# A change to a kernel

A Trainium2 kernel in raw Bass. Each change is traced through the code before it is run; then its result is given, and at the end why.

## The inputs

From the reference program:

~~~python
kernel_name = 'mk_rec_standalone_d1_rec_r8_08f6ec'
~~~

The reference program's inputs, by name, type and shape:

~~~text
r_z: int32 [4096, 48]
L0_rec_w1: float32 [512, 2304]
L0_rec_b1: float32 [512]
L0_rec_g1: float32 [512]
L0_rec_be1: float32 [512]
L0_rec_m1: float32 [512]
L0_rec_v1: float32 [512]
L0_rec_w2: float32 [256, 512]
L0_rec_b2: float32 [256]
L0_rec_g2: float32 [256]
L0_rec_be2: float32 [256]
L0_rec_m2: float32 [256]
L0_rec_v2: float32 [256]
L0_rec_rw1: float32 [2, 256, 256]
L0_rec_rb1: float32 [2, 256]
L0_rec_rg1: float32 [2, 256]
L0_rec_rbe1: float32 [2, 256]
L0_rec_rm1: float32 [2, 256]
L0_rec_rv1: float32 [2, 256]
L0_rec_rw2: float32 [2, 256, 256]
L0_rec_rb2: float32 [2, 256]
L0_rec_rg2: float32 [2, 256]
L0_rec_rbe2: float32 [2, 256]
L0_rec_rm2: float32 [2, 256]
L0_rec_rv2: float32 [2, 256]
L0_rec_wout: float32 [1, 256]
L0_rec_bout: float32 [1]
~~~

## The kernel

This version passes the check below.

~~~python
from contextlib import ExitStack
import concourse.bass as bass
from concourse import mybir
ALU = mybir.AluOpType
ACT = mybir.ActivationFunctionType
F32 = mybir.dt.float32
F32R = mybir.dt.float32r
I32 = mybir.dt.int32
P = 128
B, N, C = 4096, 48, 48
HD1, HD2, BLOCKS = 512, 256, 2
EPS = 1e-5
TB = 512
TILES = B // TB
NG, CG = 8, 16
GROUPS, CGROUPS = N // NG, C // CG
CHUNKS = GROUPS * CGROUPS
M1, M2 = HD1 // P, HD2 // P
SLOTS = 9
CHUNKS_PER_STAGE = 3
assert CHUNKS % SLOTS == 0
BN_COLS = M1 + M2 + BLOCKS * 2 * M2
BN_FC1, BN_FC2 = 0, M1
V_B, V_G, V_BE, V_M, V_V = range(5)
DENSE_CHUNKS = M1 + BLOCKS * 2 * M2
def bn_res(i, half):
    return M1 + M2 + (2 * i + half) * M2
def w_res(i, half):
    return M1 + (2 * i + half) * M2
def mlp_kernel(nc, z_t, w1_t, dense_t, bn_vectors, wout_t, bout, categories, y):
    with ExitStack() as ctx:
        def sb(name, shape, dt=F32):
            return ctx.enter_context(nc.sbuf_tensor(name, shape, dt))
        def psum(name):
            return ctx.enter_context(nc.psum_tensor(name, [P, TB], F32))
        def sem(name):
            return ctx.enter_context(nc.semaphore(name))
        w1_raw = sb("w1_raw", [P, CHUNKS, HD1])
        w1_hi = sb("w1_hi", [P, CHUNKS, HD1], F32R)
        w1_lo = sb("w1_lo", [P, CHUNKS, HD1], F32R)
        dense_w = sb("dense_w", [P, DENSE_CHUNKS, HD2])
        ones = sb("ones", [P, 1])
        cats = sb("cats", [P, CGROUPS])
        vectors = sb("vectors", [P, 5, BN_COLS])
        wout = sb("wout", [P, M2])
        bout_sb = sb("bout_sb", [1, 1])
        bn_scale = sb("bn_scale", [P, BN_COLS])
        bn_shift = sb("bn_shift", [P, BN_COLS])
        bn_tmp = sb("bn_tmp", [P, 4, BN_COLS])
        z_bc = sb("z_bc", [P, GROUPS, TB], I32)
        onehot = sb("onehot", [P, SLOTS, TB], F32R)
        h1 = sb("h1", [P, M1, TB])
        x = [sb(f"x{i}", [P, M2, TB]) for i in range(BLOCKS + 1)]
        hid = [sb(f"hid{i}", [P, M2, TB]) for i in range(BLOCKS)]
        presum = [sb(f"presum{i}", [P, M2, TB]) for i in range(BLOCKS)]
        weighted = sb("weighted", [P, 2, TB])
        y_row = sb("y_row", [1, TB])
        fc1_ps = [psum(f"fc1_ps{m}") for m in range(M1)]
        even_ps = [psum(f"even_ps{m}") for m in range(M2)]
        odd_ps = [psum(f"odd_ps{m}") for m in range(M2)]
        z_in = [sem(f"z_in{g}") for g in range(GROUPS)]
        w1_in = [sem(f"w1_in{k}") for k in range(CHUNKS)]
        small_in = sem("small_in")
        cats_in = sem("cats_in")
        dense_in = sem("dense_in")
        w1_hi_ready = sem("w1_hi_ready")
        w1_lo_ready = sem("w1_lo_ready")
        sqrt_ready = sem("sqrt_ready")
        bn_step = sem("bn_step")
        bn_ready = sem("bn_ready")
        onehot_ready = sem("onehot_ready")
        onehot_used = sem("onehot_used")
        fc1_summed = sem("fc1_summed")
        h1_ready = sem("h1_ready")
        fc2_summed = sem("fc2_summed")
        x_ready = [sem(f"x{i}_ready") for i in range(BLOCKS + 1)]
        first_summed = [sem(f"first_summed{i}") for i in range(BLOCKS)]
        hid_ready = [sem(f"hid{i}_ready") for i in range(BLOCKS)]
        second_summed = [sem(f"second_summed{i}") for i in range(BLOCKS)]
        presum_ready = [sem(f"presum{i}_ready") for i in range(BLOCKS)]
        weighted_step = sem("weighted_step")
        weighted_ready = sem("weighted_ready")
        y_summed = sem("y_summed")
        y_ready = sem("y_ready")
        y_stored = sem("y_stored")
        def z_rows(g, t):
            rows = z_t[g * NG:(g + 1) * NG, bass.ts(t, TB)]
            return rows.partition_broadcast(CG)
        block = ctx.enter_context(nc.Block())
        @block.sync
        def _(sp):
            def load_z(g, t):
                sp.dma_start(z_bc[:, g, :], z_rows(g, t)).then_inc(z_in[g], 16)
            def reload_z(t):
                for g in range(GROUPS):
                    sp.wait_ge(onehot_ready, CHUNKS * (t - 1) + CGROUPS * (g + 1))
                    load_z(g, t)
            def store_y(t):
                sp.wait_ge(y_ready, t + 1)
                sp.dma_start(y[:, bass.ts(t, TB)], y_row[:, :]).then_inc(y_stored, 16)
            sp.dma_start(cats[:, :], categories).then_inc(cats_in, 16)
            for g in range(GROUPS):
                load_z(g, 0)
                for k in range(CGROUPS * g, CGROUPS * (g + 1)):
                    sp.dma_start(w1_raw[:, k, :], w1_t[k]).then_inc(w1_in[k], 16)
            sp.dma_start(vectors[:, :, :], bn_vectors).then_inc(small_in, 16)
            sp.dma_start(wout[:, :], wout_t).then_inc(small_in, 16)
            sp.dma_start(bout_sb[:, :], bout).then_inc(small_in, 16)
            sp.dma_start(dense_w[:, :, :], dense_t).then_inc(dense_in, 16)
            reload_z(1)
            with sp.Fori(2, TILES) as t:
                reload_z(t)
                store_y(t - 2)
            store_y(TILES - 2)
            store_y(TILES - 1)
            sp.wait_ge(y_stored, 16 * TILES)
        @block.tensor
        def _(pe):
            def fc1_chunk(t, k):
                pe.wait_ge(onehot_ready, CHUNKS * t + k + 1)
                for m in range(M1):
                    if k == 0 and not (isinstance(t, int) and t == 0):
                        pe.wait_ge(h1_ready, M1 * (t - 1) + m + 1)
                    cols = slice(m * P, (m + 1) * P)
                    nc.tensor.matmul(fc1_ps[m][:, :], w1_hi[:, k, cols], onehot[:, k % SLOTS, :],
                                     start=(k == 0), stop=False)
                    last = nc.tensor.matmul(fc1_ps[m][:, :], w1_lo[:, k, cols],
                                            onehot[:, k % SLOTS, :],
                                            start=False, stop=(k == CHUNKS - 1))
                    if k == CHUNKS - 1 and m < M1 - 1:
                        last.then_inc(fc1_summed, 1)
                if k == CHUNKS - 1:
                    last.then_inc(fc1_summed, 1)
                else:
                    last.then_inc(onehot_used, 1)
            def small_layer(out_ps, w_chunk, src, k_chunks, summed):
                for m in range(M2):
                    for k in range(k_chunks):
                        last = nc.tensor.matmul(out_ps[m][:, :],
                                                dense_w[:, w_chunk + k, m * P:(m + 1) * P],
                                                src[:, k, :], start=(k == 0),
                                                stop=(k == k_chunks - 1))
                    last.then_inc(summed, 1)
            def stage(s, t):
                if s == 0:
                    pe.wait_ge(h1_ready, M1 * (t + 1))
                    small_layer(even_ps, 0, h1, M1, fc2_summed)
                elif s <= 2 * BLOCKS:
                    i, half = divmod(s - 1, 2)
                    if half == 0:
                        pe.wait_ge(x_ready[i], M2 * (t + 1))
                        if i == 0 and not (isinstance(t, int) and t == 0):
                            pe.wait_ge(y_ready, t)
                        small_layer(odd_ps, w_res(i, 0), x[i], M2, first_summed[i])
                    else:
                        pe.wait_ge(hid_ready[i], M2 * (t + 1))
                        small_layer(even_ps, w_res(i, 1), hid[i], M2, second_summed[i])
                else:
                    pe.wait_ge(weighted_ready, t + 1)
                    nc.tensor.matmul(odd_ps[0][0:1, :], ones[:, 0:1], weighted[:, 1, :],
                                     start=True, stop=True).then_inc(y_summed, 1)
            def tile_step(t):
                for k in range(CHUNKS):
                    fc1_chunk(t, k)
                    if (k + 1) % CHUNKS_PER_STAGE == 0:
                        stage((k + 1) // CHUNKS_PER_STAGE - 1, t - 1)
            for k in range(CHUNKS):
                pe.wait_ge(w1_lo_ready, k + 1)
                fc1_chunk(0, k)
            pe.wait_ge(dense_in, 16)
            with pe.Fori(1, TILES) as t:
                tile_step(t)
            for s in range(2 * BLOCKS + 2):
                stage(s, TILES - 1)
        @block.scalar
        def _(act):
            def norm_relu(out, sums, col):
                return nc.scalar.activation(out, sums, ACT.Relu, bias=bn_shift[:, col:col + 1],
                                            scale=bn_scale[:, col:col + 1])
            def evacuate_fc1(t):
                for m in range(M1):
                    act.wait_ge(fc1_summed, M1 * t + m + 1)
                    norm_relu(h1[:, m, :], fc1_ps[m][:, :], BN_FC1 + m).then_inc(h1_ready, 1)
            def small_layers(t):
                for m in range(M2):
                    act.wait_ge(fc2_summed, M2 * t + m + 1)
                    norm_relu(x[0][:, m, :], even_ps[m][:, :], BN_FC2 + m).then_inc(x_ready[0], 1)
                for i in range(BLOCKS):
                    for m in range(M2):
                        act.wait_ge(first_summed[i], M2 * t + m + 1)
                        norm_relu(hid[i][:, m, :], odd_ps[m][:, :],
                                  bn_res(i, 0) + m).then_inc(hid_ready[i], 1)
                    for m in range(M2):
                        act.wait_ge(presum_ready[i], M2 * t + m + 1)
                        col = bn_res(i, 1) + m
                        nc.scalar.activation(x[i + 1][:, m, :], presum[i][:, m, :], ACT.Relu,
                                             bias=bn_shift[:, col:col + 1]
                                             ).then_inc(x_ready[i + 1], 1)
            def finish_y(t):
                act.wait_ge(y_summed, t + 1)
                if not (isinstance(t, int) and t == 0):
                    act.wait_ge(y_stored, 16 * t)
                nc.scalar.activation(y_row[:, :], odd_ps[0][0:1, :], ACT.Identity,
                                     bias=bout_sb[:, 0:1]).then_inc(y_ready, 1)
            for k in range(CHUNKS):
                act.wait_ge(w1_in[k], 16)
                nc.scalar.activation(w1_hi[:, k, :], w1_raw[:, k, :],
                                     ACT.Copy).then_inc(w1_hi_ready, 1)
            act.wait_ge(bn_step, 1)
            nc.scalar.activation(bn_tmp[:, 1, :], bn_tmp[:, 0, :], ACT.Sqrt).then_inc(sqrt_ready, 1)
            act.wait_ge(bn_ready, 1)
            evacuate_fc1(0)
            with act.Fori(1, TILES) as t:
                small_layers(t - 1)
                evacuate_fc1(t)
                finish_y(t - 1)
            small_layers(TILES - 1)
            finish_y(TILES - 1)
        @block.vector
        def _(dve):
            def make_onehot(t, k):
                g, cg = divmod(k, CGROUPS)
                if cg == 0:
                    dve.wait_ge(z_in[g], 16 * (t + 1))
                first = isinstance(t, int) and t == 0
                if not (first and k < SLOTS):
                    if k < SLOTS - 1 or k >= SLOTS:
                        before = (CHUNKS - 1) * t + k - SLOTS + 1 if k >= SLOTS else \
                            (CHUNKS - 1) * (t - 1) + CHUNKS + k - SLOTS + 1
                        dve.wait_ge(onehot_used, before)
                    else:
                        dve.wait_ge(fc1_summed, M1 * t)
                made = nc.vector.tensor_scalar(onehot[:, k % SLOTS, :], z_bc[:, g, :],
                                               cats[:, cg:cg + 1], None, ALU.is_equal)
                made.then_inc(onehot_ready, 1)
            def split_lo(k):
                dve.wait_ge(w1_in[k], 16)
                dve.wait_ge(w1_hi_ready, k + 1)
                nc.vector.tensor_tensor(w1_lo[:, k, :], w1_raw[:, k, :],
                                        w1_hi[:, k, :].bitcast(F32),
                                        ALU.subtract).then_inc(w1_lo_ready, 1)
            def add_residual(i, t):
                for m in range(M2):
                    dve.wait_ge(second_summed[i], M2 * t + m + 1)
                    col = bn_res(i, 1) + m
                    nc.vector.scalar_tensor_tensor(presum[i][:, m, :], even_ps[m][:, :],
                                                   bn_scale[:, col:col + 1], x[i][:, m, :],
                                                   ALU.mult, ALU.add).then_inc(presum_ready[i], 1)
            def weigh_output(t):
                dve.wait_ge(x_ready[BLOCKS], M2 * t + 1)
                nc.vector.tensor_scalar(weighted[:, 0, :], x[BLOCKS][:, 0, :], wout[:, 0:1], None,
                                        ALU.mult).then_inc(weighted_step, 1)
                dve.wait_ge(x_ready[BLOCKS], M2 * t + 2)
                dve.wait_ge(weighted_step, t + 1)
                nc.vector.scalar_tensor_tensor(weighted[:, 1, :], x[BLOCKS][:, 1, :], wout[:, 1:2],
                                               weighted[:, 0, :], ALU.mult,
                                               ALU.add).then_inc(weighted_ready, 1)
            def fold_batch_norm():
                steps = [0]
                def done(ins):
                    steps[0] += 1
                    ins.then_inc(bn_step, 1)
                    dve.wait_ge(bn_step, steps[0])
                var, root, inv, t3 = (bn_tmp[:, i, :] for i in range(4))
                dve.wait_ge(small_in, 48)
                done(nc.vector.tensor_scalar(var, vectors[:, V_V, :], EPS, None, ALU.add))
                dve.wait_ge(sqrt_ready, 1)
                done(nc.vector.reciprocal(inv, root))
                done(nc.vector.tensor_tensor(t3, inv, inv, ALU.mult))
                done(nc.vector.tensor_tensor(t3, t3, var, ALU.mult))
                done(nc.vector.tensor_scalar(t3, t3, -0.5, 1.5, ALU.mult, ALU.add))
                done(nc.vector.tensor_tensor(inv, inv, t3, ALU.mult))
                done(nc.vector.tensor_tensor(bn_scale[:, :], vectors[:, V_G, :], inv, ALU.mult))
                done(nc.vector.tensor_tensor(t3, vectors[:, V_B, :], vectors[:, V_M, :],
                                             ALU.subtract))
                done(nc.vector.tensor_tensor(t3, t3, bn_scale[:, :], ALU.mult))
                nc.vector.tensor_tensor(bn_shift[:, :], t3, vectors[:, V_BE, :],
                                        ALU.add).then_inc(bn_ready, 1)
            def tile_step(t):
                for k in range(CHUNKS):
                    make_onehot(t, k)
                for i in range(BLOCKS):
                    add_residual(i, t - 1)
                weigh_output(t - 1)
            nc.vector.memset(ones[:, :], 1.0)
            dve.wait_ge(cats_in, 16)
            for k in range(CHUNKS):
                if k == SLOTS:
                    fold_batch_norm()
                make_onehot(0, k)
                split_lo(k)
            with dve.Fori(1, TILES) as t:
                tile_step(t)
            for i in range(BLOCKS):
                add_residual(i, TILES - 1)
            weigh_output(TILES - 1)
def kernel(**inputs):
    import numpy as np
    import concourse.bacc as bacc
    from concourse.bass_utils import run_bass_kernel_spmd
    def get(name):
        return np.asarray(inputs["L0_rec_" + name])
    def columns(v):
        return v.reshape(-1, P).T
    def per_feature(name):
        parts = [columns(get(name + "1")), columns(get(name + "2"))]
        for i in range(BLOCKS):
            parts += [columns(get("r" + name + "1")[i]), columns(get("r" + name + "2")[i])]
        return np.concatenate(parts, axis=1)
    w1 = get("w1").T.reshape(GROUPS, NG, CGROUPS, CG, HD1).transpose(0, 2, 3, 1, 4)
    dense = [get("w2").T.reshape(M1, P, HD2)]
    for i in range(BLOCKS):
        dense += [get("rw1")[i].T.reshape(M2, P, HD2), get("rw2")[i].T.reshape(M2, P, HD2)]
    partition = np.arange(P)[:, None]
    arrays = {
        "z_t": np.asarray(inputs["r_z"]).T,
        "w1_t": w1.reshape(CHUNKS, P, HD1),
        "dense_t": np.concatenate(dense, axis=0).transpose(1, 0, 2),
        "bn_vectors": np.stack([per_feature(n) for n in ("b", "g", "be", "m", "v")], axis=1),
        "wout_t": columns(get("wout").reshape(-1)),
        "bout": get("bout").reshape(1, 1),
        "categories": (partition // NG + CG * np.arange(CGROUPS)[None, :]).astype(np.float32),
    }
    arrays = {name: np.ascontiguousarray(a) for name, a in arrays.items()}
    nc = bacc.Bacc("TRN2", target_bir_lowering=False, num_devices=1)
    args = [nc.dram_tensor(name, a.shape, mybir.dt.from_np(a.dtype), kind="ExternalInput").ap()
            for name, a in arrays.items()]
    out = nc.dram_tensor("y", (1, B), F32, kind="ExternalOutput").ap()
    mlp_kernel(nc, *args, out)
    r = run_bass_kernel_spmd(nc, [arrays], core_ids=[0])
    return r.results[0]["y"].reshape(-1)
~~~

## The check

Each version is built for the chip and then run in the instruction-level simulator with its race detector on. The run must end, and the outputs must be finite and agree with the reference within bounds. A version can fail by a data race, a semaphore race, a deadlock, NaN or inf, wrong values, a read of memory that it has not written, or a refusal by the build. The simulator fills memory that was never written with NaN and refuses most reads of bytes that still belong to an earlier tile.

## Change 1, to the kernel above

~~~diff
--- before.py
+++ after.py
@@ -18,7 +18,10 @@
 M1, M2 = HD1 // P, HD2 // P
 SLOTS = 9
 CHUNKS_PER_STAGE = 3
-assert CHUNKS % SLOTS == 0
+TAIL_START = CHUNKS - CHUNKS_PER_STAGE
+LAST_PARTS = 2
+WARM_UP = 8
+assert CHUNKS % SLOTS == 0 and M1 == 2 * M2
 BN_COLS = M1 + M2 + BLOCKS * 2 * M2
 BN_FC1, BN_FC2 = 0, M1
 V_B, V_G, V_BE, V_M, V_V = range(5)
@@ -39,7 +42,7 @@
         w1_hi = sb("w1_hi", [P, CHUNKS, HD1], F32R)
         w1_lo = sb("w1_lo", [P, CHUNKS, HD1], F32R)
         dense_w = sb("dense_w", [P, DENSE_CHUNKS, HD2])
-        ones = sb("ones", [P, 1])
+        ones = sb("ones", [P, P], F32R)
         cats = sb("cats", [P, CGROUPS])
         vectors = sb("vectors", [P, 5, BN_COLS])
         wout = sb("wout", [P, M2])
@@ -47,6 +50,7 @@
         bn_scale = sb("bn_scale", [P, BN_COLS])
         bn_shift = sb("bn_shift", [P, BN_COLS])
         bn_tmp = sb("bn_tmp", [P, 4, BN_COLS])
+        warm = sb("warm", [P, TB], mybir.dt.bfloat16)
         z_bc = sb("z_bc", [P, GROUPS, TB], I32)
         onehot = sb("onehot", [P, SLOTS, TB], F32R)
         h1 = sb("h1", [P, M1, TB])
@@ -54,15 +58,21 @@
         hid = [sb(f"hid{i}", [P, M2, TB]) for i in range(BLOCKS)]
         presum = [sb(f"presum{i}", [P, M2, TB]) for i in range(BLOCKS)]
         weighted = sb("weighted", [P, 2, TB])
+        weighted_hi = sb("weighted_hi", [P, TB], F32R)
+        weighted_lo = sb("weighted_lo", [P, TB], F32R)
         y_row = sb("y_row", [1, TB])
         fc1_ps = [psum(f"fc1_ps{m}") for m in range(M1)]
         even_ps = [psum(f"even_ps{m}") for m in range(M2)]
         odd_ps = [psum(f"odd_ps{m}") for m in range(M2)]
         z_in = [sem(f"z_in{g}") for g in range(GROUPS)]
         w1_in = [sem(f"w1_in{k}") for k in range(CHUNKS)]
-        small_in = sem("small_in")
+        vectors_in = sem("vectors_in")
+        wout_in = sem("wout_in")
+        bout_in = sem("bout_in")
         cats_in = sem("cats_in")
         dense_in = sem("dense_in")
+        warm_set = sem("warm_set")
+        ones_set = sem("ones_set")
         w1_hi_ready = sem("w1_hi_ready")
         w1_lo_ready = sem("w1_lo_ready")
         sqrt_ready = sem("sqrt_ready")
@@ -78,19 +88,26 @@
         hid_ready = [sem(f"hid{i}_ready") for i in range(BLOCKS)]
         second_summed = [sem(f"second_summed{i}") for i in range(BLOCKS)]
         presum_ready = [sem(f"presum{i}_ready") for i in range(BLOCKS)]
-        weighted_step = sem("weighted_step")
+        weighted_first = sem("weighted_first")
         weighted_ready = sem("weighted_ready")
+        weighted_hi_ready = sem("weighted_hi_ready")
+        weighted_lo_ready = sem("weighted_lo_ready")
         y_summed = sem("y_summed")
         y_ready = sem("y_ready")
         y_stored = sem("y_stored")
-        def z_rows(g, t):
-            rows = z_t[g * NG:(g + 1) * NG, bass.ts(t, TB)]
-            return rows.partition_broadcast(CG)
+        y_row_free = sem("y_row_free")
+        whole = (slice(0, TB), even_ps, odd_ps)
+        half = TB // LAST_PARTS
+        last_parts = [(slice(0, half), even_ps, odd_ps),
+                      (slice(half, TB), fc1_ps[:M2], fc1_ps[M2:])]
+        def is_first(n):
+            return isinstance(n, int) and n == 0
         block = ctx.enter_context(nc.Block())
         @block.sync
         def _(sp):
             def load_z(g, t):
-                sp.dma_start(z_bc[:, g, :], z_rows(g, t)).then_inc(z_in[g], 16)
+                rows = z_t[g * NG:(g + 1) * NG, bass.ts(t, TB)]
+                sp.dma_start(z_bc[:, g, :], rows.partition_broadcast(CG)).then_inc(z_in[g], 16)
             def reload_z(t):
                 for g in range(GROUPS):
                     sp.wait_ge(onehot_ready, CHUNKS * (t - 1) + CGROUPS * (g + 1))
@@ -98,80 +115,126 @@
             def store_y(t):
                 sp.wait_ge(y_ready, t + 1)
                 sp.dma_start(y[:, bass.ts(t, TB)], y_row[:, :]).then_inc(y_stored, 16)
-            sp.dma_start(cats[:, :], categories).then_inc(cats_in, 16)
-            for g in range(GROUPS):
+                sp.wait_ge(y_stored, 16 * (t + 1))
+                sp.sem_inc(y_row_free, 1)
+            sp.sem_inc(y_row_free, 1)
+            load_z(0, 0)
+            for k in range(1, CGROUPS):
+                sp.dma_start(w1_raw[:, k, :], w1_t[k]).then_inc(w1_in[k], 16)
+            sp.dma_start(vectors[:, :, :], bn_vectors).then_inc(vectors_in, 16)
+            sp.dma_start(wout[:, :], wout_t).then_inc(wout_in, 16)
+            sp.dma_start(bout_sb[:, :], bout).then_inc(bout_in, 16)
+            for g in range(1, GROUPS):
                 load_z(g, 0)
                 for k in range(CGROUPS * g, CGROUPS * (g + 1)):
                     sp.dma_start(w1_raw[:, k, :], w1_t[k]).then_inc(w1_in[k], 16)
-            sp.dma_start(vectors[:, :, :], bn_vectors).then_inc(small_in, 16)
-            sp.dma_start(wout[:, :], wout_t).then_inc(small_in, 16)
-            sp.dma_start(bout_sb[:, :], bout).then_inc(small_in, 16)
             sp.dma_start(dense_w[:, :, :], dense_t).then_inc(dense_in, 16)
             reload_z(1)
             with sp.Fori(2, TILES) as t:
                 reload_z(t)
                 store_y(t - 2)
             store_y(TILES - 2)
-            store_y(TILES - 1)
-            sp.wait_ge(y_stored, 16 * TILES)
+            last = TILES - 1
+            for part, (cols, _, _) in enumerate(last_parts):
+                sp.wait_ge(y_ready, last + part + 1)
+                sp.dma_start(y[:, last * TB + cols.start:last * TB + cols.stop],
+                             y_row[:, cols]).then_inc(y_stored, 16)
+            sp.wait_ge(y_stored, 16 * (last + LAST_PARTS))
+        @block.gpsimd
+        def _(pool):
+            nc.gpsimd.memset(warm[:, :], 0.0).then_inc(warm_set, 1)
         @block.tensor
         def _(pe):
+            def fc1_product(m, k):
+                cols = slice(m * P, (m + 1) * P)
+                nc.tensor.matmul(fc1_ps[m][:, :], w1_hi[:, k, cols], onehot[:, k % SLOTS, :],
+                                 start=(k == 0), stop=False)
+                return nc.tensor.matmul(fc1_ps[m][:, :], w1_lo[:, k, cols],
+                                        onehot[:, k % SLOTS, :], start=False,
+                                        stop=(k == CHUNKS - 1))
             def fc1_chunk(t, k):
                 pe.wait_ge(onehot_ready, CHUNKS * t + k + 1)
                 for m in range(M1):
-                    if k == 0 and not (isinstance(t, int) and t == 0):
+                    if k == 0 and not is_first(t):
                         pe.wait_ge(h1_ready, M1 * (t - 1) + m + 1)
-                    cols = slice(m * P, (m + 1) * P)
-                    nc.tensor.matmul(fc1_ps[m][:, :], w1_hi[:, k, cols], onehot[:, k % SLOTS, :],
-                                     start=(k == 0), stop=False)
-                    last = nc.tensor.matmul(fc1_ps[m][:, :], w1_lo[:, k, cols],
-                                            onehot[:, k % SLOTS, :],
-                                            start=False, stop=(k == CHUNKS - 1))
-                    if k == CHUNKS - 1 and m < M1 - 1:
-                        last.then_inc(fc1_summed, 1)
-                if k == CHUNKS - 1:
+                    last = fc1_product(m, k)
+                last.then_inc(onehot_used, 1)
+            def fc1_last_chunks(t):
+                pe.wait_ge(onehot_ready, CHUNKS * (t + 1))
+                for m in range(M1):
+                    for k in range(TAIL_START, CHUNKS):
+                        last = fc1_product(m, k)
                     last.then_inc(fc1_summed, 1)
+            def small_layer(out_ps, cols, w_chunk, src, k_chunks, src_ready, before, summed):
+                for k in range(k_chunks):
+                    pe.wait_ge(src_ready, before + k + 1)
+                    for m in range(M2):
+                        last = nc.tensor.matmul(out_ps[m][:, cols],
+                                                dense_w[:, w_chunk + k, m * P:(m + 1) * P],
+                                                src[:, k, cols], start=(k == 0),
+                                                stop=(k == k_chunks - 1))
+                        if k == k_chunks - 1:
+                            last.then_inc(summed, 1)
+            def fc2(n, h1_before, part):
+                cols, even, _ = part
+                small_layer(even, cols, 0, h1, M1, h1_ready, h1_before, fc2_summed)
+            def block_layer(s, n, part):
+                cols, even, odd = part
+                i, second = divmod(s, 2)
+                if second:
+                    small_layer(even, cols, w_res(i, 1), hid[i], M2, hid_ready[i], M2 * n,
+                                second_summed[i])
                 else:
-                    last.then_inc(onehot_used, 1)
-            def small_layer(out_ps, w_chunk, src, k_chunks, summed):
-                for m in range(M2):
-                    for k in range(k_chunks):
-                        last = nc.tensor.matmul(out_ps[m][:, :],
-                                                dense_w[:, w_chunk + k, m * P:(m + 1) * P],
-                                                src[:, k, :], start=(k == 0),
-                                                stop=(k == k_chunks - 1))
-                    last.then_inc(summed, 1)
+                    if i == 0 and not is_first(n):
+                        pe.wait_ge(y_ready, n)
+                    small_layer(odd, cols, w_res(i, 0), x[i], M2, x_ready[i], M2 * n,
+                                first_summed[i])
+            def sum_y(t):
+                pe.wait_ge(weighted_hi_ready, t + 1)
+                nc.tensor.matmul(odd_ps[0][:, :], ones[:, :], weighted_hi[:, :],
+                                 start=True, stop=False)
+                pe.wait_ge(weighted_lo_ready, t + 1)
+                nc.tensor.matmul(odd_ps[0][:, :], ones[:, :], weighted_lo[:, :],
+                                 start=False, stop=True).then_inc(y_summed, 1)
             def stage(s, t):
                 if s == 0:
-                    pe.wait_ge(h1_ready, M1 * (t + 1))
-                    small_layer(even_ps, 0, h1, M1, fc2_summed)
+                    fc2(t, M1 * t, whole)
                 elif s <= 2 * BLOCKS:
-                    i, half = divmod(s - 1, 2)
-                    if half == 0:
-                        pe.wait_ge(x_ready[i], M2 * (t + 1))
-                        if i == 0 and not (isinstance(t, int) and t == 0):
-                            pe.wait_ge(y_ready, t)
-                        small_layer(odd_ps, w_res(i, 0), x[i], M2, first_summed[i])
-                    else:
-                        pe.wait_ge(hid_ready[i], M2 * (t + 1))
-                        small_layer(even_ps, w_res(i, 1), hid[i], M2, second_summed[i])
+                    block_layer(s - 1, t, whole)
                 else:
-                    pe.wait_ge(weighted_ready, t + 1)
-                    nc.tensor.matmul(odd_ps[0][0:1, :], ones[:, 0:1], weighted[:, 1, :],
-                                     start=True, stop=True).then_inc(y_summed, 1)
+                    sum_y(t)
             def tile_step(t):
-                for k in range(CHUNKS):
+                for k in range(TAIL_START):
                     fc1_chunk(t, k)
                     if (k + 1) % CHUNKS_PER_STAGE == 0:
                         stage((k + 1) // CHUNKS_PER_STAGE - 1, t - 1)
-            for k in range(CHUNKS):
+                fc1_last_chunks(t)
+                stage(2 * BLOCKS + 1, t - 1)
+            pe.wait_ge(warm_set, 1)
+            for _ in range(WARM_UP):
+                nc.tensor.matmul(odd_ps[1][:, :], warm[:, 0:P], warm[:, :], start=True, stop=True)
+            for k in range(TAIL_START):
                 pe.wait_ge(w1_lo_ready, k + 1)
                 fc1_chunk(0, k)
+            pe.wait_ge(w1_lo_ready, CHUNKS)
+            fc1_last_chunks(0)
             pe.wait_ge(dense_in, 16)
+            pe.wait_ge(ones_set, 1)
             with pe.Fori(1, TILES) as t:
                 tile_step(t)
-            for s in range(2 * BLOCKS + 2):
-                stage(s, TILES - 1)
+            last = TILES - 1
+            for part in last_parts:
+                fc2(last, M1 * last, part)
+            for s in range(2 * BLOCKS):
+                for n, part in enumerate(last_parts):
+                    block_layer(s, last if n == 0 else last + n, part)
+            for n, (cols, _, odd) in enumerate(last_parts):
+                for m in range(M2):
+                    pe.wait_ge(x_ready[BLOCKS], M2 * (last + n) + m + 1)
+                    end = nc.tensor.matmul(odd[0][0:1, cols], wout[:, m:m + 1],
+                                           x[BLOCKS][:, m, cols], start=(m == 0),
+                                           stop=(m == M2 - 1))
+                end.then_inc(y_summed, 1)
         @block.scalar
         def _(act):
             def norm_relu(out, sums, col):
@@ -181,27 +244,32 @@
                 for m in range(M1):
                     act.wait_ge(fc1_summed, M1 * t + m + 1)
                     norm_relu(h1[:, m, :], fc1_ps[m][:, :], BN_FC1 + m).then_inc(h1_ready, 1)
-            def small_layers(t):
+            def after_fc2(n, part):
+                cols, even, _ = part
                 for m in range(M2):
-                    act.wait_ge(fc2_summed, M2 * t + m + 1)
-                    norm_relu(x[0][:, m, :], even_ps[m][:, :], BN_FC2 + m).then_inc(x_ready[0], 1)
-                for i in range(BLOCKS):
-                    for m in range(M2):
-                        act.wait_ge(first_summed[i], M2 * t + m + 1)
-                        norm_relu(hid[i][:, m, :], odd_ps[m][:, :],
-                                  bn_res(i, 0) + m).then_inc(hid_ready[i], 1)
-                    for m in range(M2):
-                        act.wait_ge(presum_ready[i], M2 * t + m + 1)
-                        col = bn_res(i, 1) + m
-                        nc.scalar.activation(x[i + 1][:, m, :], presum[i][:, m, :], ACT.Relu,
-                                             bias=bn_shift[:, col:col + 1]
-                                             ).then_inc(x_ready[i + 1], 1)
-            def finish_y(t):
-                act.wait_ge(y_summed, t + 1)
-                if not (isinstance(t, int) and t == 0):
-                    act.wait_ge(y_stored, 16 * t)
-                nc.scalar.activation(y_row[:, :], odd_ps[0][0:1, :], ACT.Identity,
+                    act.wait_ge(fc2_summed, M2 * n + m + 1)
+                    norm_relu(x[0][:, m, cols], even[m][:, cols],
+                              BN_FC2 + m).then_inc(x_ready[0], 1)
+            def after_first(i, n, part):
+                cols, _, odd = part
+                for m in range(M2):
+                    act.wait_ge(first_summed[i], M2 * n + m + 1)
+                    norm_relu(hid[i][:, m, cols], odd[m][:, cols],
+                              bn_res(i, 0) + m).then_inc(hid_ready[i], 1)
+            def after_second(i, n, part):
+                cols = part[0]
+                for m in range(M2):
+                    act.wait_ge(presum_ready[i], M2 * n + m + 1)
+                    col = bn_res(i, 1) + m
+                    nc.scalar.activation(x[i + 1][:, m, cols], presum[i][:, m, cols], ACT.Relu,
+                                         bias=bn_shift[:, col:col + 1]
+                                         ).then_inc(x_ready[i + 1], 1)
+            def finish_y(n, cols, odd):
+                act.wait_ge(y_summed, n + 1)
+                nc.scalar.activation(y_row[:, cols], odd[0][0:1, cols], ACT.Identity,
                                      bias=bout_sb[:, 0:1]).then_inc(y_ready, 1)
+            act.dma_start(w1_raw[:, 0, :], w1_t[0]).then_inc(w1_in[0], 16)
+            act.dma_start(cats[:, :], categories).then_inc(cats_in, 16)
             for k in range(CHUNKS):
                 act.wait_ge(w1_in[k], 16)
                 nc.scalar.activation(w1_hi[:, k, :], w1_raw[:, k, :],
@@ -209,52 +277,73 @@
             act.wait_ge(bn_step, 1)
             nc.scalar.activation(bn_tmp[:, 1, :], bn_tmp[:, 0, :], ACT.Sqrt).then_inc(sqrt_ready, 1)
             act.wait_ge(bn_ready, 1)
+            act.wait_ge(bout_in, 16)
             evacuate_fc1(0)
             with act.Fori(1, TILES) as t:
-                small_layers(t - 1)
+                after_fc2(t - 1, whole)
+                for i in range(BLOCKS):
+                    after_first(i, t - 1, whole)
+                    after_second(i, t - 1, whole)
+                act.wait_ge(weighted_ready, t)
+                nc.scalar.activation(weighted_hi[:, :], weighted[:, 1, :],
+                                     ACT.Copy).then_inc(weighted_hi_ready, 1)
                 evacuate_fc1(t)
-                finish_y(t - 1)
-            small_layers(TILES - 1)
-            finish_y(TILES - 1)
+                act.wait_ge(y_row_free, t)
+                finish_y(t - 1, slice(0, TB), odd_ps)
+            last = TILES - 1
+            for n, part in enumerate(last_parts):
+                after_fc2(last + n, part)
+            for i in range(BLOCKS):
+                for n, part in enumerate(last_parts):
+                    after_first(i, last + n, part)
+                for n, part in enumerate(last_parts):
+                    after_second(i, last + n, part)
+            act.wait_ge(y_row_free, TILES)
+            for n, (cols, _, odd) in enumerate(last_parts):
+                finish_y(last + n, cols, odd)
         @block.vector
         def _(dve):
             def make_onehot(t, k):
                 g, cg = divmod(k, CGROUPS)
                 if cg == 0:
                     dve.wait_ge(z_in[g], 16 * (t + 1))
-                first = isinstance(t, int) and t == 0
-                if not (first and k < SLOTS):
-                    if k < SLOTS - 1 or k >= SLOTS:
-                        before = (CHUNKS - 1) * t + k - SLOTS + 1 if k >= SLOTS else \
-                            (CHUNKS - 1) * (t - 1) + CHUNKS + k - SLOTS + 1
-                        dve.wait_ge(onehot_used, before)
+                if not (is_first(t) and k < SLOTS):
+                    if k >= SLOTS:
+                        dve.wait_ge(onehot_used, TAIL_START * t + k - SLOTS + 1)
+                    elif k + SLOTS < TAIL_START:
+                        dve.wait_ge(onehot_used, TAIL_START * (t - 1) + k + SLOTS + 1)
                     else:
                         dve.wait_ge(fc1_summed, M1 * t)
-                made = nc.vector.tensor_scalar(onehot[:, k % SLOTS, :], z_bc[:, g, :],
-                                               cats[:, cg:cg + 1], None, ALU.is_equal)
-                made.then_inc(onehot_ready, 1)
+                nc.vector.tensor_scalar(onehot[:, k % SLOTS, :], z_bc[:, g, :],
+                                        cats[:, cg:cg + 1], None,
+                                        ALU.is_equal).then_inc(onehot_ready, 1)
             def split_lo(k):
                 dve.wait_ge(w1_in[k], 16)
                 dve.wait_ge(w1_hi_ready, k + 1)
                 nc.vector.tensor_tensor(w1_lo[:, k, :], w1_raw[:, k, :],
                                         w1_hi[:, k, :].bitcast(F32),
                                         ALU.subtract).then_inc(w1_lo_ready, 1)
-            def add_residual(i, t):
+            def add_residual(i, n, part):
+                cols, even, _ = part
                 for m in range(M2):
-                    dve.wait_ge(second_summed[i], M2 * t + m + 1)
+                    dve.wait_ge(second_summed[i], M2 * n + m + 1)
                     col = bn_res(i, 1) + m
-                    nc.vector.scalar_tensor_tensor(presum[i][:, m, :], even_ps[m][:, :],
-                                                   bn_scale[:, col:col + 1], x[i][:, m, :],
+                    nc.vector.scalar_tensor_tensor(presum[i][:, m, cols], even[m][:, cols],
+                                                   bn_scale[:, col:col + 1], x[i][:, m, cols],
                                                    ALU.mult, ALU.add).then_inc(presum_ready[i], 1)
             def weigh_output(t):
                 dve.wait_ge(x_ready[BLOCKS], M2 * t + 1)
                 nc.vector.tensor_scalar(weighted[:, 0, :], x[BLOCKS][:, 0, :], wout[:, 0:1], None,
-                                        ALU.mult).then_inc(weighted_step, 1)
+                                        ALU.mult).then_inc(weighted_first, 1)
                 dve.wait_ge(x_ready[BLOCKS], M2 * t + 2)
-                dve.wait_ge(weighted_step, t + 1)
+                dve.wait_ge(weighted_first, t + 1)
                 nc.vector.scalar_tensor_tensor(weighted[:, 1, :], x[BLOCKS][:, 1, :], wout[:, 1:2],
                                                weighted[:, 0, :], ALU.mult,
                                                ALU.add).then_inc(weighted_ready, 1)
+                dve.wait_ge(weighted_hi_ready, t + 1)
+                nc.vector.tensor_tensor(weighted_lo[:, :], weighted[:, 1, :],
+                                        weighted_hi[:, :].bitcast(F32),
+                                        ALU.subtract).then_inc(weighted_lo_ready, 1)
             def fold_batch_norm():
                 steps = [0]
                 def done(ins):
@@ -262,7 +351,7 @@
                     ins.then_inc(bn_step, 1)
                     dve.wait_ge(bn_step, steps[0])
                 var, root, inv, t3 = (bn_tmp[:, i, :] for i in range(4))
-                dve.wait_ge(small_in, 48)
+                dve.wait_ge(vectors_in, 16)
                 done(nc.vector.tensor_scalar(var, vectors[:, V_V, :], EPS, None, ALU.add))
                 dve.wait_ge(sqrt_ready, 1)
                 done(nc.vector.reciprocal(inv, root))
@@ -276,24 +365,22 @@
                 done(nc.vector.tensor_tensor(t3, t3, bn_scale[:, :], ALU.mult))
                 nc.vector.tensor_tensor(bn_shift[:, :], t3, vectors[:, V_BE, :],
                                         ALU.add).then_inc(bn_ready, 1)
-            def tile_step(t):
+            dve.wait_ge(cats_in, 16)
+            for k in range(CHUNKS):
+                make_onehot(0, k)
+                split_lo(k)
+            nc.vector.memset(ones[:, :].bitcast(F32), 1.0).then_inc(ones_set, 1)
+            fold_batch_norm()
+            dve.wait_ge(wout_in, 16)
+            with dve.Fori(1, TILES) as t:
                 for k in range(CHUNKS):
                     make_onehot(t, k)
                 for i in range(BLOCKS):
-                    add_residual(i, t - 1)
+                    add_residual(i, t - 1, whole)
                 weigh_output(t - 1)
-            nc.vector.memset(ones[:, :], 1.0)
-            dve.wait_ge(cats_in, 16)
-            for k in range(CHUNKS):
-                if k == SLOTS:
-                    fold_batch_norm()
-                make_onehot(0, k)
-                split_lo(k)
-            with dve.Fori(1, TILES) as t:
-                tile_step(t)
             for i in range(BLOCKS):
-                add_residual(i, TILES - 1)
-            weigh_output(TILES - 1)
+                for n, part in enumerate(last_parts):
+                    add_residual(i, TILES - 1 + n, part)
 def kernel(**inputs):
     import numpy as np
     import concourse.bacc as bacc
~~~

### Trace

**Step 1. Hunks in order.** The constants are GROUPS 6, CGROUPS 3, CHUNKS 18, M1 4, M2 2, TILES 8, BLOCKS 2.
- Constants: TAIL_START 15, LAST_PARTS 2, WARM_UP 8.
- Buffers: `ones` grows to [P,P] F32R; `warm`, `weighted_hi` and `weighted_lo` are new.
- Semaphores: `small_in` is split in three; `warm_set`, `ones_set`, `weighted_first`, the hi/lo pair and `y_row_free` are new.
- `last_parts`: columns 0:256 on even_ps/odd_ps, columns 256:512 on fc1_ps[0:2]/fc1_ps[2:4].
- Sync: load order, `y_row_free` increments, last tile stored in two halves.
- Pool: memset of `warm`.
- Tensor: warm-up matmuls, three tail chunks looped m-outer, k-outer small layers, split-precision `sum_y`, last tile in two parts.
- Scalar: functions take a count `n` and a part; two DMAs issued here; `weighted_hi` copy.
- Vector: new `onehot_used` counts, `weighted_lo`, batch-norm fold moved after the prologue.

**Step 2. Space and new operands.** Bytes per partition: w1 110592, dense 12288, z_bc 12288, onehot 18432, h1 8192, x 12288, hid 8192, presum 8192, weighted 4096, y_row 2048, hi/lo 4096, warm 1024, ones 512, and under 1 KiB of small tensors. That is about 203,000 against about 212,800 usable, so it fits. PSUM still has eight one-bank tensors. `warm` is in SBUF, so the GpSimd memset is legal; PE waits for `warm_set`. `ones` is set through an F32 view; the Trainium skill does not say whether the build objects to an F32 write feeding an F32R operand, so that remains a small doubt.

**Step 3. Loads.** Is every w1 chunk loaded once? Sync loads k=1,2, then 3..17; scalar issues `act.dma_start(w1_raw[:, 0, :], w1_t[0])`. All 18 are covered, each with its own `w1_in[k]`. `cats_in` is awaited by vector, `vectors_in` in the fold, `wout_in` before the vector loop, `bout_in` by scalar before `evacuate_fc1(0)`. PE's late read of `wout` follows vector's wait through `weighted_lo_ready`.

**Step 4. Onehot slots.** PE increments `onehot_used` 15 times per tile. At t=0, k=9 waits 1, the use of chunk 0; k=17 waits 9, chunk 8. At t=1, k=0 waits 15·0+0+10=10, chunk 9; k=5 waits 15, chunk 14; k=6,7,8 reuse the slots of chunks 15..17 and wait `fc1_summed` ≥ 4, which comes after the whole tail. At t=7, k=0 waits 100 = 90+10. Counts and slots agree.

**Step 5. Can the loop body cycle?** At t=1, vector needs chunk 8 used before its k=17; chunk 8 precedes stage 2. Stage 3 needs `x_ready[1]`, hence `add_residual(0)`, which follows onehot 17. That is available before chunk 11. The tail follows stage 4; `weighted_ready` depends on stage 4 alone, so scalar copies `weighted_hi`, then evacuates the tail. `sum_y` waits for hi and lo, and neither needs anything later from PE. No cycle appears.

**Step 6. Reuse in the loop.** `weighted_hi` is rewritten only after scalar has passed `y_summed` of the prior tile. `weighted_lo` is rewritten by vector after `x_ready[2]` of the new tile, which scalar raises after that same wait. even_ps is rewritten by `fc2` after `sum_y`, whose wait follows vector's read. odd_ps is rewritten by stage 1 after `y_ready` ≥ n. The two groups open in k-outer `small_layer` sit in different banks, so the `first_mm` rule in the Trainium skill's PSUM page (one matmul clears a whole bank's bits) does no harm.

**Step 7. `y_row_free`.** It starts at 1; each `store_y` adds 1 after its DMA count is full. `finish_y(0)` waits 1; `finish_y(6)` waits 7, needing stores 0..5. At the end `wait_ge(y_row_free, TILES)` needs 8 = 1+7 stores. Sync reaches `store_y(6)` after its loop, and `y_ready` 7 comes from `finish_y(6)`. It closes. The last `y_stored` wait is 16·9=144 = 7·16+32.

**Step 8. Last tile, fc2.** With last=7, part 0 waits `h1_ready` 29..32, then writes even_ps. Part 1 writes fc1_ps[0:2] columns 256:512. Could scalar still be reading fc1_ps? Part 0 already waited for 32, after all four evacuations. `fc2_summed` goes 14→16→18, and scalar waits 15,16 for n=7 and 17,18 for n=8. `x_ready[0]` reaches 18.

**Step 9. Last tile, block layers.** The call is `block_layer(s, last if n == 0 else last + n, part)`, so the second part is called with n=8. For s=0, `divmod(0, 2)` gives i=0, second=0, and the branch runs `if i == 0 and not is_first(n): pe.wait_ge(y_ready, n)`.
- Part 0: waits `y_ready` ≥ 7, met by `finish_y(6)`, scalar's final loop trip.
- Part 1: `is_first(8)` is False, so PE waits `y_ready` ≥ 8.

Does anything else raise `y_ready`? Only `finish_y` increments it. Trips t=1..7 give exactly 7. The eighth is `finish_y(last + 0, ...)`, which first runs `act.wait_ge(y_summed, 8)`.

**Step 10. Who raises `y_summed` to 8?** `sum_y` for tiles 0..6 gives 7. The next increment is `end.then_inc(y_summed, 1)` in the final PE loop, after all `block_layer` calls. PE runs its stream in order and sits at the wait before s=0 of part 1. Scalar, meanwhile, can finish `after_first(0, 7)`, then waits `first_summed[0]` ≥ 17, which only the blocked part 1 layer supplies. Vector waits `second_summed[0]` ≥ 15, issued by PE later. Sync waits `y_ready` ≥ 8. All four wait in a closed cycle. The count n that is right for `x_ready` (M2·8+1=17) is wrong for `y_ready`, where part 1 writes fc1_ps[2:] and no y evacuation of that part exists.

**Step 11. Remaining places.** The second-layer calls have no `y_ready` wait, and `add_residual` counts 15..18 match. Prologue: vector's fold waits `sqrt_ready`, scalar's Sqrt waits `bn_step` 1 after all w1_hi copies; it closes. The warm-up writes odd_ps[1], which only PE touches until stage 1.

**Step 12. Weighing.** Tiles 0 to 6 are expected to proceed correctly. The PE wait for `y_ready` ≥ 8 in the last tile cannot be met on any schedule. The only competing doubt is the F32 view write to `ones`, which no stated rule forbids. The forecast is a hang.

Verdict before the run: it deadlocks (chance of passing: 3 in 100).

### Result

The version deadlocked.

~~~text
DeadlockException: Deadlock detected!
simulate(): machine quiescent with 25 timeline(s) still parked — deadlock:
  core 0 I-1093: parked on SemWait { wait: SyncWait { sync_type: semaphore, id: 148, ant_name: Some("second_summed0"), wait_mode: sem_ge_imm, wait_value: Some(15), wait_reg: None }, receive_overhead_ns: 7 }
  core 0 I-1122: parked on SemWait { wait: SyncWait { sync_type: semaphore, id: 96, ant_name: Some("barrier_Pool_Activation_PE_DVE_SP_gather"), wait_mode: sem_ge_imm, wait_value: Some(4), wait_reg: None }, receive_overhead_ns: 8 }
  core 0 I-168: parked on SemWait { wait: SyncWait { sync_type: semaphore, id: 157, ant_name: Some("y_ready"), wait_mode: sem_ge_imm, wait_value: Some(8), wait_reg: None }, receive_overhead_ns: 0 }
  core 0 I-662: parked on SemWait { wait: SyncWait { sync_type: semaphore, id: 157, ant_name: Some("y_ready"), wait_mode: sem_ge_imm, wait_value: Some(8), wait_reg: None }, receive_overhead_ns: 12 }
[cut]
~~~

## Trying a fix

Steps 9 and 10 found this: I-662 and I-168 both park on `y_ready` ≥ 8, and I-1093 on `second_summed0` ≥ 15. The listing is cut. The repair must confine the `y_ready` wait to layers writing `odd_ps`; only part 0 overwrites sums that `finish_y(6)` reads.

~~~diff
--- before.py
+++ after.py
@@ -186,5 +186,5 @@
                                 second_summed[i])
                 else:
-                    if i == 0 and not is_first(n):
+                    if i == 0 and odd is odd_ps and not is_first(n):
                         pe.wait_ge(y_ready, n)
                     small_layer(odd, cols, w_res(i, 0), x[i], M2, x_ready[i], M2 * n,
~~~

`whole` and part 0 carry the list `odd_ps` itself, so their wait stays; part 1 carries the slice `fc1_ps[M2:]` and skips it. Its banks were evacuated before `h1_ready` reached 32, which `fc2` awaited. Tail counts then close: `y_summed` 8 and 9, `y_ready` 8 and 9, `y_stored` 144. The risk is the tail never yet run, mainly its half-width products and wrong values there; by the counts it should pass. Chance of passing: 90 in 100.

The patched version passed the check.

The run bears out the cause and shows the tail closing with right values; the patched version was not run on a chip. The patch cures the fault and gives up none of the change: part 0 keeps its wait. The forecast's "the tail never yet run" is false: PE had passed both `fc2` parts, half-width products included, and part 0's first layer before it parked. Nor "must" the repair confine the wait: by the code, a wait of part 1 for `y_ready` ≥ 7 would also be met (not run).

## Why change 1 failed

The deciding rule comes from the code: an in-order stream must not wait for a count that only its own later work makes possible. Before the change the line was `pe.wait_ge(y_ready, t)`, and t ended at 7, a count that earlier tiles supply. A chip would hang too, by the code alone (not run).

The trace in hindsight. The verdict before the run was right. Step 9 decided it with "`is_first(8)` is False, so PE waits `y_ready` ≥ 8", and step 10 showed why 8 never comes.

Two statements in step 10 are false. The first is "All four wait in a closed cycle". PE and scalar already close a loop, and vector stands in a longer one: scalar awaits `presum_ready[0]` ≥ 15 from vector before it can raise `y_ready` to 8, and vector's parked wait needs PE. Sync is only held up: `y_row_free` can already reach 8 through `store_y(6)`, so sync's last stores are not needed. The second is "no y evacuation of that part exists": the last `finish_y`, with n=8, reads `fc1_ps[2]`. What does not exist is an earlier y evacuation of those banks for part 1's first layer to wait for.

The recounted numbers hold: 202,880 bytes, slot waits 10, 15 and 100, `y_stored` 144. The doubt in step 2 over the F32 view of `ones` is settled for build and simulator, since the patched version keeps that line and passes.

To carry over. When the last trip of a loop is split into parts and a running part count is passed to a function, check each wait in it separately: a count right for semaphores that earlier layers raise per part may exceed what one raised only at the end of the tile has reached. Ask also whether the buffer it guarded is still the one being written.
